# A change to a kernel

A Trainium2 kernel in Tile for eight cores. Each change is traced through the code before it is run; then its result is given, and at the end why.

## The inputs

From the reference program:

~~~python
kernel_name = 'mk_seq_postln_d1_jaxref_r4_e8eba2'
~~~

The reference program's inputs, by name, type and shape, before any split over the cores:

~~~text
L0_attn_x: bfloat16 [1, 4096, 512]
L0_attn_Wq: bfloat16 [512, 512]
L0_attn_Wk: bfloat16 [512, 512]
L0_attn_Wv: bfloat16 [512, 512]
L0_attn_Wg: bfloat16 [512, 512]
L0_attn_Wp: bfloat16 [512, 512]
L0_ffn_W_up: bfloat16 [2048, 512]
L0_ffn_W_gate: bfloat16 [2048, 512]
L0_ffn_W_down: bfloat16 [512, 2048]
~~~

## The kernel

This version passes the check below. Lines that stand in the diff are not repeated here, as marked.

~~~python
import concourse.bass as bass
import concourse.tile as tile
from concourse import mybir
from concourse.libnrt import PhysicalAddress, get_dma_mask_from_physical, logical_to_physical_core_id
AF = mybir.ActivationFunctionType
ALU = mybir.AluOpType
AX = mybir.AxisListType
ET = mybir.EngineType
F32 = mybir.dt.float32
BF16 = mybir.dt.bfloat16
I32 = mybir.dt.int32
MESH = ("core_a", "core_b", "hbm")
GROUPS = [list(range(8))]
RMS_EPS = 1.1920928955078125e-07
LN_EPS = 1e-5
Q_EPS = 1e-8
MAGIC = float(0x5F3759DF)
def input_shard_spec():
    return {
        "L0_attn_x": (None, MESH, None),
        "L0_attn_Wq": (("core_a", "core_b"), "hbm"),
        "L0_attn_Wg": (("core_a", "core_b"), "hbm"),
        "L0_attn_Wp": (("core_a", "core_b"), "hbm"),
        "L0_ffn_W_up": (MESH, None),
        "L0_ffn_W_gate": (MESH, None),
        "L0_ffn_W_down": (None, MESH),
    }
def kernel(tc, ins, outs):
    nc = tc.nc
    x_d = ins["L0_attn_x"]
    out_d = outs[0]
    P = 128
    H = 256
    with (
        tc.sbuf_pool(name="sb", bufs=1) as sb,
# ... lines 36 to 42 stand in the diff
        def mm_tile():
            return pmm.tile([P, 512], F32, name="mm")
        def tp_tile():
            return ptp.tile([P, 1024], BF16, name="tp")
        x_sb = S([P, 4, 512], BF16, "x_sb")
        xv = x_d[0].rearrange("(t p) d -> p t d", p=P)
        wk_nat = S([P, 4, 512], BF16, "wk_nat")
        wv_nat = S([P, 4, 512], BF16, "wv_nat")
        sh_nat = S([P, 3, 256], BF16, "sh_nat")
        wu_nat = S([P, 2, 512], BF16, "wu_nat")
        wg_nat = S([P, 2, 512], BF16, "wgt_nat")
        wd_nat = S([P, 4, 256], BF16, "wd_nat")
        def rows(nm):
            return ins[nm].rearrange("(t p) d -> p t d", p=P)
# ... lines 57 to 92 stand in the diff
        kv_rcv = S([P, 2048], BF16, "kv_rcv")
        pf_loc = S([P, 2048], BF16, "pf_loc")
        pf_rcv = S([P, 2048], BF16, "pf_rcv")
# ... lines 96 to 145 stand in the diff
                nc.vector.tensor_copy(out=xT[:, :, t * P : (t + 1) * P], in_=tp[:, 0:512].rearrange("p (k n) -> p k n", k=4))
# ... lines 147 to 206 stand in the diff
            bcast(sc_all[:], sc_loc[:], 1, repeat="R p c -> S p R c")
            kva = S([P, 2048], BF16, "kva")
            def kv_half(h):
                for kd in range(4):
                    ps = mm_tile()
                    for t in (2 * h, 2 * h + 1):
                        nc.tensor.matmul(ps[:], lhsT=k_sb[:, t, kd * P : (kd + 1) * P], rhs=v_sb[:, t, :], start=t == 2 * h, stop=t == 2 * h + 1)
                    sl = slice(kd * 512, (kd + 1) * 512)
                    if h == 0:
# ... lines 216 to 243 stand in the diff
                    for et in range(2):
# ... lines 245 to 251 stand in the diff
            nc.tensor.matmul(sbp[:, 0:32], lhsT=c_one[:], rhs=sc_all[:].rearrange("p r c -> p (r c)"), start=True, stop=True)
            scl = S([P, 4], F32, "scl")
            thr = S([P, 4], F32, "thr")
            nthr = S([P, 4], F32, "nthr")
            sgd = S([P, 1], F32, "sgd")
            nc.vector.tensor_reduce(out=scl[:], in_=sbp[:, 0:32].rearrange("p (r c) -> p c r", c=4), axis=AX.X, op=ALU.add)
            nc.vector.tensor_scalar(out=scl[:], in0=scl[:], scalar1=Q_EPS, scalar2=None, op0=ALU.add)
# ... lines 259 to 274 stand in the diff
                    nc.tensor.matmul(ps[:], lhsT=qgp_all[:, 2 * ot + kd // 2, i, kd % 2, :], rhs=xnT[:, kd, :], start=kd == 0, stop=kd == 3)
                if i == 0:
                    nc.scalar.activation(out=qT[:, ot, :], in_=ps[:], func=AF.Silu)
                else:
                    nc.scalar.activation(out=tg[:, ot, :], in_=ps[:], func=AF.Tanh, scale=0.5)
            for ot in range(4):
                proj_t(0, ot)
            for h in range(4):
# ... lines 283 to 302 stand in the diff
            for h in range(2):
                ps = mm_tile()
                b = h * H
                for kd in range(4):
                    nc.tensor.matmul(ps[:, 0:H], lhsT=kT[:, kd, b : b + P], rhs=qT[:, kd, b : b + H], start=kd == 0, stop=kd == 3)
                for kd in range(4):
                    nc.tensor.matmul(ps[:, H : H + P], lhsT=kT[:, kd, b + P : b + H], rhs=qT[:, kd, b + P : b + H], start=kd == 0, stop=kd == 3)
# ... lines 310 to 316 stand in the diff
                for pr in range(2):
                    ps = mm_tile()
                    po[h, pr] = ps
                    for e2 in range(2):
                        et = 2 * pr + e2
# ... lines 322 to 401 stand in the diff
                    masks = [get_dma_mask_from_physical(phys[r], phys[0]) for r in range(8)]
                    if rank == 0:
                        cc.wait_inc(s, sum(m.bit_count() for m in masks[1:]), acquire=[o_rcv[t][:]])
                    else:
                        to = PhysicalAddress.from_phys(phys[0], node_id=arm.node_id_4)
                        cc.remote_dma(o_rcv[t][:, rank - 1, :], o_loc[t][:], remote_sem=s, pid=to.pnc, routing_id=to.rid, dma_engine_mask=masks[rank])
                nc.sync.dma_start(out=ov[t][:, 0, :], in_=o_loc[t][:])
                nc.sync.dma_start(out=ov[t][:, 1:8, :], in_=o_rcv[t][:])
~~~

## The check

Each version is built for the chip and then run in the instruction-level simulator with its race detector on. The run must end, and the outputs must be finite and agree with the reference within bounds. A version can fail by a data race, a semaphore race, a deadlock, NaN or inf, wrong values, a read of memory that it has not written, or a refusal by the build. The simulator fills memory that was never written with NaN and refuses most reads of bytes that still belong to an earlier tile. Tile gives a tile its slot at its first write; tiles of one tag take their slots in the order in which the code first writes them, while other ready work may be reordered; a deadlock over slots is found when the kernel is built. The race detector takes semaphore waits and drains, with what follows from them, as order. Queue order serves between TensorE's matmuls and transposes, except in the row-tile case below; on another engine it does not order a compute instruction's write after an earlier compute instruction's read, whatever the distance. It also counts as data races, when nothing orders them, two engines on one PSUM bank and 32-partition quadrant, reads included; two matmuls from different row tiles of one tiling mode into one bank and quadrant; and two Pool instructions in which different Q7 cores both read or both write the same 16 partitions, the cores being counted from each operand's start partition. A wait on an engine's compute instruction covers its earlier compute instructions. Most reads of SBUF or PSUM bytes last written under another tensor's name are refused, padding included.

## Change 1, to the kernel above

~~~diff
--- before.py
+++ after.py
@@ -36,7 +36,7 @@
         tc.sbuf_pool(name="wk", bufs=2) as wk,
         tc.psum_pool(name="ptp", bufs=2) as ptp,
         tc.psum_pool(name="pmm", bufs=6) as pmm,
-        tc.manual_schedule(engines={ET.PE, ET.Activation, ET.DVE, ET.SP}),
+        tc.manual_schedule(engines={ET.PE, ET.Activation, ET.DVE, ET.SP, ET.Pool}),
     ):
         def S(shape, dt, name, tag=None):
             return sb.tile(shape, dt, name=name, tag=tag or name)
@@ -57,36 +57,37 @@
         nc.sync.dma_start(out=x_sb[:, 0:2, :], in_=xv[:, 0:2, :])
         nc.scalar.dma_start(out=wk_nat[:], in_=rows("L0_attn_Wk"))
         nc.sync.dma_start(out=x_sb[:, 2:4, :], in_=xv[:, 2:4, :])
-        nc.sync.dma_start(out=wv_nat[:], in_=rows("L0_attn_Wv"))
         for i, n in enumerate("qgp"):
             nc.sync.dma_start(out=sh_nat[:, i, :], in_=ins[f"L0_attn_W{n}"][:, :])
+        nc.sync.dma_start(out=wv_nat[:], in_=rows("L0_attn_Wv"))
         nc.sync.dma_start(out=wu_nat[:], in_=rows("L0_ffn_W_up"))
         nc.sync.dma_start(out=wg_nat[:], in_=rows("L0_ffn_W_gate"))
         nc.sync.dma_start(out=wd_nat[:], in_=rows("L0_ffn_W_down"))
+        tiny = S([P, 1], F32, "tiny")
+        nc.vector.memset(tiny[:], 0.0)
+        warm = S([P, 512], BF16, "warm")
+        nc.vector.memset(warm[:], 0.0)
+        nc.scalar.activation(out=tiny[:], in_=tiny[:], func=AF.Silu)
         ident = S([P, P], BF16, "ident")
         nc.gpsimd.memset(ident[:], 1.0)
         nc.gpsimd.affine_select(out=ident[:], in_=ident[:], compare_op=ALU.is_equal, fill=0.0, base=0, pattern=[[1, P]], channel_multiplier=-1)
-        warm = S([P, 512], BF16, "warm")
-        nc.vector.memset(warm[:], 0.0)
-        cmask = S([P, 3 * P], BF16, "cmask")
-        nc.gpsimd.memset(cmask[:], 1.0)
-        for b in (0, 2):
-            nc.gpsimd.affine_select(out=cmask[:, b * P : (b + 1) * P], in_=cmask[:, b * P : (b + 1) * P], compare_op=ALU.is_ge, fill=0.0, base=0, pattern=[[1, P]], channel_multiplier=-1)
-        pmat = S([P, P], BF16, "pmat")
-        nc.gpsimd.memset(pmat[:], 0.0)
-        for k in range(1, 8):
-            nc.gpsimd.affine_select(out=pmat[:], in_=pmat[:], compare_op=ALU.not_equal, fill=1.0, base=-16 * k, pattern=[[1, P]], channel_multiplier=-1)
+        ident2 = S([P, P], BF16, "ident2")
+        nc.vector.tensor_scalar(out=ident2[:], in0=ident[:], scalar1=2.0, scalar2=None, op0=ALU.mult)
+        ones = S([P, P], BF16, "ones")
+        nc.vector.memset(ones[:], 1.0)
         c_red = S([P, 16], F32, "c_red")
         nc.vector.memset(c_red[:], 1.0 / (16.0 * 1048576.0))
         c_one = S([16, P], F32, "c_one")
         nc.vector.memset(c_one[:], 1.0)
         sc_loc = S([16, 4], F32, "sc_loc")
         nc.vector.memset(sc_loc[:], 0.0)
+        cmask = S([P, 3 * P], BF16, "cmask")
+        pmat = S([P, P], BF16, "pmat")
         sc_all = S([16, 8, 4], F32, "sc_all")
         qgp_loc = S([P, 3, 2, P], BF16, "qgp_loc")
         qgp_all = S([P, 8, 3, 2, P], BF16, "qgp_all")
-        ug_loc = S([P, 2048], BF16, "ug_loc")
-        ug_all = S([P, 8, 2048], BF16, "ug_all")
+        ug_loc = [S([P, 1024], BF16, f"ug_loc{i}") for i in range(2)]
+        ug_all = [S([P, 8, 1024], BF16, f"ug_all{i}") for i in range(2)]
         dn_loc = S([P, 1024], BF16, "dn_loc")
         dn_all = S([P, 8, 1024], BF16, "dn_all")
         kv_loc = S([P, 2048], BF16, "kv_loc")
@@ -96,50 +97,60 @@
         o_loc = [S([P, 512], BF16, f"o_loc{t}") for t in range(4)]
         o_rcv = [S([P, 7, 512], BF16, f"o_rcv{t}") for t in range(4)]
         for t in range(4):
-            nc.gpsimd.memset(o_rcv[t][:], 0.0)
-        def rsqrt_cols(v, n, tag):
-            y = wk.tile([P, n], F32, name=f"rs_y{tag}", tag=f"rs_y{n}")
-            t = wk.tile([P, n], F32, name=f"rs_t{tag}", tag=f"rs_t{n}")
-            nc.vector.tensor_scalar(out=y[:].bitcast(I32), in0=v.bitcast(I32), scalar1=-0.5, scalar2=MAGIC, op0=ALU.mult, op1=ALU.add)
-            for _ in range(2):
-                nc.vector.tensor_tensor(out=t[:], in0=y[:], in1=y[:], op=ALU.mult)
-                nc.vector.scalar_tensor_tensor(out=t[:], in0=t[:], scalar=-0.5, in1=v, op0=ALU.mult, op1=ALU.mult)
-                nc.vector.scalar_tensor_tensor(out=y[:], in0=t[:], scalar=1.5, in1=y[:], op0=ALU.add, op1=ALU.mult)
-            return y
-        def layernorm(z, dst, tag):
-            st = wk.tile([P, 6], F32, name=f"st{tag}", tag="st")
-            mv = wk.tile([P, 2], F32, name=f"mv{tag}", tag="mv")
-            V = wk.tile([P, 1], F32, name=f"ve{tag}", tag="ve")
-            y = wk.tile([P, 1], F32, name=f"ln_y{tag}", tag="ln_y")
-            t = wk.tile([P, 1], F32, name=f"ln_t{tag}", tag="ln_t")
-            nc.vector.bn_stats(out=st[:], in_=z)
-            nc.vector.bn_aggr(out=mv[:], in_=st[:])
-            nc.vector.tensor_scalar(out=V[:], in0=mv[:, 1:2], scalar1=LN_EPS, scalar2=256.0, op0=ALU.add, op1=ALU.mult)
-            nc.vector.tensor_scalar(out=y[:].bitcast(I32), in0=V[:].bitcast(I32), scalar1=-0.5, scalar2=MAGIC, op0=ALU.mult, op1=ALU.add)
-            for c in (-3.0, -12.0):
-                nc.vector.scalar_tensor_tensor(out=t[:], in0=y[:], scalar=V[:], in1=y[:], op0=ALU.mult, op1=ALU.mult)
-                nc.vector.scalar_tensor_tensor(out=y[:], in0=t[:], scalar=c, in1=y[:], op0=ALU.add, op1=ALU.mult)
-            nc.vector.tensor_scalar(out=dst, in0=z, scalar1=mv[:, 0:1], scalar2=y[:], op0=ALU.subtract, op1=ALU.mult)
+            nc.gpsimd.memset(o_rcv[t][:].rearrange("p r d -> p (r d)").bitcast(F32), 0.0)
+        def layernorm(parts, eps, tag):
+            n = len(parts)
+            mv = wk.tile([P, n, 2], F32, name=f"mv{tag}", tag=f"mv{n}")
+            V = wk.tile([P, n], F32, name=f"ve{tag}", tag=f"ve{n}")
+            y = wk.tile([P, n], F32, name=f"ln_y{tag}", tag=f"ln_y{n}")
+            w = wk.tile([P, n], F32, name=f"ln_t{tag}", tag=f"ln_t{n}")
+            st = [wk.tile([P, len(p), 6], F32, name=f"st{tag}{i}", tag=f"st{len(p)}", bufs=4) for i, p in enumerate(parts)]
+            def stats(i, j):
+                nc.vector.bn_stats(out=st[i][:, j, :], in_=parts[i][j])
+            def seed():
+                for i in range(n):
+                    nc.vector.bn_aggr(out=mv[:, i, :], in_=st[i][:].rearrange("p a b -> p (a b)"))
+                nc.vector.tensor_scalar(out=V[:], in0=mv[:, :, 1], scalar1=eps, scalar2=256.0, op0=ALU.add, op1=ALU.mult)
+                nc.vector.tensor_scalar(out=y[:].bitcast(I32), in0=V[:].bitcast(I32), scalar1=-0.5, scalar2=MAGIC, op0=ALU.mult, op1=ALU.add)
+            def newton(c):
+                for i in range(n):
+                    nc.vector.scalar_tensor_tensor(out=w[:, i : i + 1], in0=y[:, i : i + 1], scalar=V[:, i : i + 1], in1=y[:, i : i + 1], op0=ALU.mult, op1=ALU.mult)
+                for i in range(n):
+                    nc.vector.scalar_tensor_tensor(out=y[:, i : i + 1], in0=w[:, i : i + 1], scalar=c, in1=y[:, i : i + 1], op0=ALU.add, op1=ALU.mult)
+            def bias():
+                nc.vector.scalar_tensor_tensor(out=V[:], in0=mv[:, :, 0], scalar=-1.0, in1=y[:], op0=ALU.mult, op1=ALU.mult)
+            def apply_dve(dst, src, i):
+                nc.vector.tensor_scalar(out=dst, in0=src, scalar1=mv[:, i, 0:1], scalar2=y[:, i : i + 1], op0=ALU.subtract, op1=ALU.mult)
+            def apply_act(dst, src, i):
+                nc.scalar.activation(out=dst, in_=src, func=AF.Identity, scale=y[:, i : i + 1], bias=V[:, i : i + 1])
+            return stats, seed, newton, bias, apply_dve, apply_act
         def tr4(dst_tile, srcs):
             for i, s in enumerate(srcs):
                 nc.tensor.transpose(dst_tile[:, i * P : (i + 1) * P], s, ident[:])
+        def evac(eng, out, in_):
+            if eng == "a":
+                nc.scalar.copy(out=out, in_=in_)
+            else:
+                nc.vector.tensor_copy(out=out, in_=in_)
         with tc.collective(
             replica_groups=GROUPS,
-            shared_outs=[sc_all[:], qgp_all[:], ug_all[:], dn_all[:], kv_rcv[:], pf_rcv[:], *[o[:] for o in o_rcv]],
-            sems=10,
+            shared_outs=[sc_all[:], qgp_all[:], ug_all[0][:], ug_all[1][:], dn_all[:], kv_rcv[:], pf_rcv[:], *[o[:] for o in o_rcv]],
+            sems=11,
         ) as cc:
             sem = list(cc.sems)
             def bcast(dst, src, s, **kw):
                 inc = cc.remote_dma_broadcast_einops(dst, src, remote_sem=sem[s], **kw)
                 cc.wait_inc(sem[s], inc, acquire=[dst])
             wps = mm_tile()
-            for _ in range(7):
+            for _ in range(6):
                 nc.tensor.matmul(wps[:], lhsT=warm[:, 0:P], rhs=warm[:], start=True, stop=True)
             ss = S([P, 4], F32, "ss")
             msq = S([P, 4], F32, "msq")
+            rx = S([P, 4], F32, "rx")
             xT = S([P, 4, 512], BF16, "xT")
             wT = {"k": S([P, 4, 512], BF16, "wkT"), "v": S([P, 4, 512], BF16, "wvT")}
-            rx = []
+            k_sb = S([P, 4, 512], BF16, "k_sb")
+            v_sb = S([P, 4, 512], BF16, "v_sb")
             def x_tr(t):
                 tp = tp_tile()
                 tr4(tp, [x_sb[:, t, kd * P : (kd + 1) * P] for kd in range(4)])
@@ -147,60 +158,73 @@
             def x_sq(t):
                 junk = wk.tile([P, 512], BF16, name="junk")
                 nc.scalar.activation(out=junk[:], in_=x_sb[:, t, :], func=AF.Square, accum_out=ss[:, t : t + 1])
-            def x_r(h):
-                sl = slice(2 * h, 2 * h + 2)
-                nc.vector.tensor_scalar(out=msq[:, sl], in0=ss[:, sl], scalar1=1.0 / 512.0, scalar2=RMS_EPS, op0=ALU.mult, op1=ALU.add)
-                r = rsqrt_cols(msq[:, sl], 2, f"x{h}")
-                rx.extend([r[:, 0:1], r[:, 1:2]])
+            def x_r():
+                w = wk.tile([P, 4], F32, name="rs_t")
+                nc.vector.tensor_scalar(out=msq[:], in0=ss[:], scalar1=1.0 / 512.0, scalar2=RMS_EPS, op0=ALU.mult, op1=ALU.add)
+                nc.vector.tensor_scalar(out=rx[:].bitcast(I32), in0=msq[:].bitcast(I32), scalar1=-0.5, scalar2=MAGIC, op0=ALU.mult, op1=ALU.add)
+                for _ in range(2):
+                    nc.vector.tensor_tensor(out=w[:], in0=rx[:], in1=rx[:], op=ALU.mult)
+                    nc.vector.scalar_tensor_tensor(out=w[:], in0=w[:], scalar=-0.5, in1=msq[:], op0=ALU.mult, op1=ALU.mult)
+                    nc.vector.scalar_tensor_tensor(out=rx[:], in0=w[:], scalar=1.5, in1=rx[:], op0=ALU.add, op1=ALU.mult)
             def w_tr(nm, src, kd, eng):
                 tp = tp_tile()
                 tr4(tp, [src[:, ot, kd * P : (kd + 1) * P] for ot in range(4)])
-                if eng == "a":
-                    nc.scalar.copy(out=wT[nm][:, kd, :], in_=tp[:, 0:512])
-                else:
-                    nc.vector.tensor_copy(out=wT[nm][:, kd, :], in_=tp[:, 0:512])
-            k_sb = S([P, 4, 512], BF16, "k_sb")
-            v_sb = S([P, 4, 512], BF16, "v_sb")
-            def proj(nm, t, dst):
+                evac(eng, wT[nm][:, kd, :], tp[:, 0:512])
+            def proj(nm, t):
                 ps = mm_tile()
                 for kd in range(4):
                     nc.tensor.matmul(ps[:], lhsT=xT[:, kd, t * P : (t + 1) * P], rhs=wT[nm][:, kd, :], start=kd == 0, stop=kd == 3)
-                nc.scalar.activation(out=dst[:, t, :], in_=ps[:], func=AF.Silu, scale=rx[t])
+                return ps
+            def silu(dst, t, ps):
+                nc.scalar.activation(out=dst[:, t, :], in_=ps[:], func=AF.Silu, scale=rx[:, t : t + 1])
             x_sq(0)
             x_sq(1)
             x_tr(0)
             x_tr(1)
-            x_r(0)
-            for kd, e in enumerate("aada"):
+            for kd, e in enumerate("dada"):
                 w_tr("k", wk_nat, kd, e)
             x_sq(2)
             x_sq(3)
+            k0 = proj("k", 0)
             x_tr(2)
             x_tr(3)
-            x_r(1)
-            proj("k", 0, k_sb)
-            proj("k", 1, k_sb)
-            for kd, e in enumerate("ddda"):
-                w_tr("v", wv_nat, kd, e)
-            proj("v", 0, v_sb)
-            proj("v", 1, v_sb)
             tp = tp_tile()
             for i in range(3):
                 for kk in range(2):
                     c = (i * 2 + kk) * P
                     nc.tensor.transpose(tp[:, c : c + P], sh_nat[:, i, kk * P : (kk + 1) * P], ident[:])
-            nc.vector.tensor_copy(out=qgp_loc[:].rearrange("p a k o -> p (a k o)"), in_=tp[:, 0:768])
+            nc.scalar.copy(out=qgp_loc[:].rearrange("p a k o -> p (a k o)"), in_=tp[:, 0:768])
             bcast(qgp_all[:].rearrange("p r a k o -> p r (a k o)"), qgp_loc[:].rearrange("p a k o -> p (a k o)"), 0, repeat="R p f -> S p R f")
+            nc.gpsimd.memset(cmask[:], 1.0)
+            for b in (0, 2):
+                nc.gpsimd.affine_select(out=cmask[:, b * P : (b + 1) * P], in_=cmask[:, b * P : (b + 1) * P], compare_op=ALU.is_ge, fill=0.0, base=0, pattern=[[1, P]], channel_multiplier=-1)
+            nc.gpsimd.memset(pmat[:], 0.0)
+            for k in range(1, 8):
+                nc.gpsimd.affine_select(out=pmat[:], in_=pmat[:], compare_op=ALU.not_equal, fill=1.0, base=-16 * k, pattern=[[1, P]], channel_multiplier=-1)
+            x_r()
+            k1 = proj("k", 1)
+            w_tr("v", wv_nat, 0, "d")
+            w_tr("v", wv_nat, 1, "a")
+            silu(k_sb, 0, k0)
+            k2 = proj("k", 2)
+            silu(k_sb, 1, k1)
+            w_tr("v", wv_nat, 2, "d")
+            w_tr("v", wv_nat, 3, "d")
+            k3 = proj("k", 3)
+            silu(k_sb, 2, k2)
+            silu(k_sb, 3, k3)
+            for t in range(4):
+                silu(v_sb, t, proj("v", t))
+            dg = S([P, 512], BF16, "dg")
+            rb = S([P, 512], BF16, "rb")
+            xnT = S([P, 4, 512], BF16, "xnT")
+            for t in range(4):
+                nc.vector.tensor_scalar(out=dg[:, t * P : (t + 1) * P], in0=ident[:], scalar1=rx[:, t : t + 1], scalar2=None, op0=ALU.mult)
+            rps = mm_tile()
+            nc.tensor.matmul(rps[:], lhsT=ones[:], rhs=dg[:], start=True, stop=True)
             ssw = S([P, 3], F32, "ssw")
             for i, w in enumerate((wu_nat, wg_nat, wd_nat)):
                 nc.vector.tensor_reduce(out=ssw[:, i : i + 1], in_=w[:].rearrange("p a b -> p (a b)"), axis=AX.X, op=ALU.add, apply_absolute_value=True)
-            proj("k", 2, k_sb)
-            proj("k", 3, k_sb)
-            proj("v", 2, v_sb)
-            proj("v", 3, v_sb)
-            xn = S([P, 4, 512], BF16, "xn")
-            for t in range(4):
-                nc.vector.tensor_scalar(out=xn[:, t, :], in0=x_sb[:, t, :], scalar1=rx[t], scalar2=None, op0=ALU.mult)
             scp = mm_tile()
             nc.tensor.matmul(scp[:16, 0:3], lhsT=c_red[:], rhs=ssw[:], start=True, stop=True)
             nc.vector.tensor_copy(out=sc_loc[:, 0:3], in_=scp[:16, 0:3])
@@ -216,28 +240,21 @@
                         nc.scalar.copy(out=kva[:, sl], in_=ps[:])
                     else:
                         nc.vector.tensor_tensor(out=kv_loc[:, sl], in0=ps[:], in1=kva[:, sl], op=ALU.add)
+            nc.scalar.copy(out=rb[:], in_=rps[:])
+            for kd in range(4):
+                nc.vector.tensor_tensor(out=xnT[:, kd, :], in0=xT[:, kd, :], in1=rb[:], op=ALU.mult)
             kv_half(0)
-            xnT = S([P, 4, 512], BF16, "xnT")
-            for t in range(4):
-                tp = tp_tile()
-                tr4(tp, [xn[:, t, kd * P : (kd + 1) * P] for kd in range(4)])
-                dst = xnT[:, :, t * P : (t + 1) * P]
-                src = tp[:, 0:512].rearrange("p (k n) -> p k n", k=4)
-                if t % 2:
-                    nc.vector.tensor_copy(out=dst, in_=src)
-                else:
-                    nc.scalar.copy(out=dst, in_=src)
             kv_half(1)
             bcast(kv_rcv[:], kv_loc[:], 2, rearrange="R (S i) f -> S (R i) f", sizes={"S": 8})
-            ugT = S([P, 2, 4, 256], BF16, "ugT")
-            dT = S([P, 2, 512], BF16, "dT")
+            ugT = S([P, 2, 2, 512], BF16, "ugT")
+            dT = S([P, 1024], BF16, "dT")
             def ffn_tr(i):
                 tp = tp_tile()
                 if i < 2:
                     w = (wu_nat, wg_nat)[i]
-                    for kd in range(4):
-                        for et in range(2):
-                            c = (kd * 2 + et) * P
+                    for et in range(2):
+                        for kd in range(4):
+                            c = (et * 4 + kd) * P
                             nc.tensor.transpose(tp[:, c : c + P], w[:, et, kd * P : (kd + 1) * P], ident[:])
                     nc.scalar.copy(out=ugT[:, i].rearrange("p k e -> p (k e)"), in_=tp[:])
                 else:
@@ -245,7 +262,7 @@
                         for dt_ in range(4):
                             c = (et * 4 + dt_) * P
                             nc.tensor.transpose(tp[:, c : c + P], wd_nat[:, dt_, et * P : (et + 1) * P], ident[:])
-                    nc.scalar.copy(out=dT[:].rearrange("p k e -> p (k e)"), in_=tp[:])
+                    nc.scalar.copy(out=dT[:], in_=tp[:])
             ffn_tr(0)
             ffn_tr(1)
             sbp = mm_tile()
@@ -259,16 +276,19 @@
             nc.vector.tensor_scalar(out=thr[:], in0=scl[:], scalar1=0.5, scalar2=None, op0=ALU.mult)
             nc.vector.tensor_scalar(out=nthr[:], in0=scl[:], scalar1=-0.5, scalar2=None, op0=ALU.mult)
             nc.vector.tensor_tensor(out=sgd[:], in0=scl[:, 1:2], in1=scl[:, 2:3], op=ALU.mult)
-            def tern(i):
-                dst = (ug_loc[:, 0:1024], ug_loc[:, 1024:2048], dn_loc[:])[i]
-                src = (ugT[:, 0].rearrange("p k e -> p (k e)"), ugT[:, 1].rearrange("p k e -> p (k e)"), dT[:].rearrange("p k e -> p (k e)"))[i]
-                neg = wk.tile([P, 1024], BF16, name="neg")
+            def tern(dst, src, i, n):
+                pos = wk.tile([P, n], BF16, name="pos", tag=f"pos{n}")
+                neg = wk.tile([P, n], BF16, name="neg", tag=f"neg{n}")
+                nc.vector.tensor_scalar(out=pos[:], in0=src, scalar1=thr[:, i : i + 1], scalar2=None, op0=ALU.is_gt)
                 nc.vector.tensor_scalar(out=neg[:], in0=src, scalar1=nthr[:, i : i + 1], scalar2=None, op0=ALU.is_lt)
-                nc.vector.scalar_tensor_tensor(out=dst, in0=src, scalar=thr[:, i : i + 1], in1=neg[:], op0=ALU.is_gt, op1=ALU.subtract)
-            tern(0)
+                nc.vector.tensor_tensor(out=dst, in0=pos[:], in1=neg[:], op=ALU.subtract)
+            kT = S([P, 4, 512], BF16, "kT", tag="wkT")
+            def k_tr(t, eng):
+                tp = tp_tile()
+                tr4(tp, [k_sb[:, t, kd * P : (kd + 1) * P] for kd in range(4)])
+                evac(eng, kT[:, :, t * P : (t + 1) * P], tp[:, 0:512].rearrange("p (k n) -> p k n", k=4))
             qT = S([P, 4, 512], BF16, "qT")
             tg = S([P, 4, 512], BF16, "tg")
-            kT = S([P, 4, 512], BF16, "kT", tag="xn")
             def proj_t(i, ot):
                 ps = mm_tile()
                 for kd in range(4):
@@ -283,20 +303,14 @@
                 ps = mm_tile()
                 sl = slice(h * 512, (h + 1) * 512)
                 nc.tensor.matmul(ps[:], lhsT=pmat[:], rhs=kv_rcv[:, sl], start=True, stop=True)
-                if h % 2 == 0:
-                    nc.vector.tensor_copy(out=pf_loc[:, sl], in_=ps[:])
-                else:
-                    nc.scalar.copy(out=pf_loc[:, sl], in_=ps[:])
+                evac("da"[h % 2], pf_loc[:, sl], ps[:])
             bcast(pf_rcv[:], pf_loc[:], 3, rearrange="R (S i) f -> S (R i) f", sizes={"S": 8})
-            tern(1)
-            bcast(ug_all[:], ug_loc[:], 4, repeat="R p f -> S p R f")
             for t in range(4):
-                tp = tp_tile()
-                tr4(tp, [k_sb[:, t, kd * P : (kd + 1) * P] for kd in range(4)])
-                nc.vector.tensor_copy(out=kT[:, :, t * P : (t + 1) * P], in_=tp[:, 0:512].rearrange("p (k n) -> p k n", k=4))
-            ffn_tr(2)
-            tern(2)
-            bcast(dn_all[:], dn_loc[:], 5, repeat="R p f -> S p R f")
+                k_tr(t, "da"[t % 2])
+            for et in range(2):
+                for i in range(2):
+                    tern(ug_loc[et][:, i * 512 : (i + 1) * 512], ugT[:, i, et], i, 512)
+                bcast(ug_all[et][:], ug_loc[et][:], 4 + et, repeat="R p f -> S p R f")
             for ot in range(4):
                 proj_t(1, ot)
             sT = []
@@ -310,7 +324,7 @@
                 s = S([P, 3 * P], BF16, f"sT{h}")
                 nc.vector.tensor_tensor(out=s[:], in0=ps[:, 0 : 3 * P], in1=cmask[:], op=ALU.mult)
                 sT.append(s)
-            og = S([P, 4, 512], BF16, "og")
+            og = S([P, 4, 512], BF16, "og", tag="kv_loc")
             pf2 = S([P, 2048], BF16, "pf2")
             po = {}
             def pv(h):
@@ -322,80 +336,132 @@
                         c = e2 * H
                         nc.tensor.matmul(ps[:, c : c + H], lhsT=v_sb[:, 2 * h, et * P : (et + 1) * P], rhs=sT[h][:, 0:H], start=e2 == 0, stop=False)
                         nc.tensor.matmul(ps[:, c + P : c + H], lhsT=v_sb[:, 2 * h + 1, et * P : (et + 1) * P], rhs=sT[h][:, H : H + P], start=False, stop=False)
-            def inter(h):
+            def inter(h, pr):
                 st = (pf_rcv, pf2)[h]
-                for pr in range(2):
-                    ps = po[h, pr]
-                    for e2 in range(2):
-                        et = 2 * pr + e2
-                        c = e2 * H
-                        for kd in range(4):
-                            nc.tensor.matmul(ps[:, c : c + H], lhsT=st[:, kd * 512 + et * P : kd * 512 + (et + 1) * P], rhs=qT[:, kd, h * H : (h + 1) * H], start=False, stop=e2 == 1 and kd == 3)
-                    nc.vector.scalar_tensor_tensor(
-                        out=og[:, 2 * pr : 2 * pr + 2, h * H : (h + 1) * H],
-                        in0=tg[:, 2 * pr : 2 * pr + 2, h * H : (h + 1) * H],
-                        scalar=1.0,
-                        in1=ps[:].rearrange("p (e n) -> p e n", e=2),
-                        op0=ALU.add,
-                        op1=ALU.mult,
-                    )
+                ps = po[h, pr]
+                for e2 in range(2):
+                    et = 2 * pr + e2
+                    c = e2 * H
+                    for kd in range(4):
+                        nc.tensor.matmul(ps[:, c : c + H], lhsT=st[:, kd * 512 + et * P : kd * 512 + (et + 1) * P], rhs=qT[:, kd, h * H : (h + 1) * H], start=False, stop=e2 == 1 and kd == 3)
+            def gate(h, pr):
+                nc.vector.scalar_tensor_tensor(
+                    out=og[:, 2 * pr : 2 * pr + 2, h * H : (h + 1) * H],
+                    in0=tg[:, 2 * pr : 2 * pr + 2, h * H : (h + 1) * H],
+                    scalar=1.0,
+                    in1=po[h, pr][:].rearrange("p (e n) -> p e n", e=2),
+                    op0=ALU.add,
+                    op1=ALU.mult,
+                )
             x1 = S([P, 4, 512], BF16, "x1", tag="wv_nat")
             x1T = S([P, 4, 512], BF16, "x1T", tag="wk_nat")
             def out_proj(t):
                 ps = mm_tile()
+                nc.tensor.matmul(ps[:], lhsT=ident2[:], rhs=x_sb[:, t, :], start=True, stop=False)
                 for et in range(4):
-                    nc.tensor.matmul(ps[:], lhsT=og[:, et, t * P : (t + 1) * P], rhs=qgp_all[:, et // 2 :: 2, 2, et % 2, :], start=et == 0, stop=et == 3)
-                z = wk.tile([P, 512], F32, name="z")
-                nc.vector.scalar_tensor_tensor(out=z[:], in0=ps[:], scalar=0.5, in1=x_sb[:, t, :], op0=ALU.mult, op1=ALU.add)
-                layernorm(z[:], x1[:, t, :], f"a{t}")
-            def x1_tr(t):
+                    nc.tensor.matmul(ps[:], lhsT=og[:, et, t * P : (t + 1) * P], rhs=qgp_all[:, et // 2 :: 2, 2, et % 2, :], start=False, stop=et == 3)
+                return ps
+            def x1_tr(t, eng):
                 tp = tp_tile()
                 tr4(tp, [x1[:, t, kd * P : (kd + 1) * P] for kd in range(4)])
-                nc.scalar.copy(out=x1T[:, :, t * P : (t + 1) * P], in_=tp[:, 0:512].rearrange("p (k n) -> p k n", k=4))
+                evac(eng, x1T[:, :, t * P : (t + 1) * P], tp[:, 0:512].rearrange("p (k n) -> p k n", k=4))
+            nc.vector.tensor_tensor(out=pf2[:], in0=pf_rcv[:], in1=kva[:], op=ALU.add)
             pv(0)
-            nc.vector.tensor_tensor(out=pf2[:], in0=pf_rcv[:], in1=kva[:], op=ALU.add)
-            inter(0)
             pv(1)
-            inter(1)
-            out_proj(0)
-            out_proj(1)
-            out_proj(2)
-            out_proj(3)
-            x1_tr(0)
-            x1_tr(1)
+            for pr in range(2):
+                inter(0, pr)
+                gate(0, pr)
+            z0 = out_proj(0)
+            z1 = out_proj(1)
+            stats, seed, newton, bias, ap_dve, ap_act = layernorm([[z0[:]], [z1[:]]], 4.0 * LN_EPS, "a")
+            stats(0, 0)
+            stats(1, 0)
+            inter(1, 0)
+            seed()
+            gate(1, 0)
+            inter(1, 1)
+            newton(-3.0)
+            gate(1, 1)
+            newton(-12.0)
+            bias()
+            ap_act(x1[:, 0, :], z0[:], 0)
+            ap_dve(x1[:, 1, :], z1[:], 1)
+            ffn_tr(2)
+            z2 = out_proj(2)
+            x1_tr(0, "d")
+            z3 = out_proj(3)
+            x1_tr(1, "d")
+            stats, seed, newton, bias, ap_dve, ap_act = layernorm([[z2[:]], [z3[:]]], 4.0 * LN_EPS, "b")
+            stats(0, 0)
+            stats(1, 0)
+            seed()
+            newton(-3.0)
+            newton(-12.0)
+            bias()
+            ap_act(x1[:, 2, :], z2[:], 0)
+            ap_dve(x1[:, 3, :], z3[:], 1)
             hT = [S([P, 4, 512], BF16, f"hT{i}", tag=n) for i, n in enumerate(("wkT", "wvT", "xT", "xnT"))]
-            def up_gate(e, lo, hi):
-                R, et = e // 2, e % 2
+            def up_gate(j, lo, hi):
+                R, et = j % 8, j // 8
                 n = hi - lo
                 pu = mm_tile()
-                pg = mm_tile()
-                for i, ps in enumerate((pu, pg)):
+                if n <= H:
+                    pg, gu = pu[:, n : 2 * n], pu[:, 0:n]
+                else:
+                    pg_ = mm_tile()
+                    pg, gu = pg_[:, 0:n], pu[:, 0:n]
+                for i, ps in enumerate((gu, pg)):
                     for kd in range(4):
-                        off = i * 1024 + kd * 256 + et * P
-                        nc.tensor.matmul(ps[:, 0:n], lhsT=ug_all[:, R, off : off + P], rhs=x1T[:, kd, lo:hi], start=kd == 0, stop=kd == 3)
+                        off = (i * 4 + kd) * P
+                        nc.tensor.matmul(ps, lhsT=ug_all[et][:, R, off : off + P], rhs=x1T[:, kd, lo:hi], start=kd == 0, stop=kd == 3)
                 su = wk.tile([P, 512], BF16, name="su")
-                nc.scalar.activation(out=su[:, 0:n], in_=pu[:, 0:n], func=AF.Silu, scale=scl[:, 0:1])
-                nc.vector.tensor_tensor(out=hT[e // 4][:, e % 4, lo:hi], in0=pg[:, 0:n], in1=su[:, 0:n], op=ALU.mult)
-            NA = 4
-            for e in range(NA - 1):
-                up_gate(e, 0, H)
-            x1_tr(2)
-            x1_tr(3)
+                nc.scalar.activation(out=su[:, 0:n], in_=gu, func=AF.Silu, scale=scl[:, 0:1])
+                nc.vector.scalar_tensor_tensor(out=hT[j // 4][:, j % 4, lo:hi], in0=pg, scalar=sgd[:], in1=su[:, 0:n], op0=ALU.mult, op1=ALU.mult)
+            NA = 6
+            for j in range(NA - 1):
+                up_gate(j, 0, H)
+            x1_tr(2, "a")
+            x1_tr(3, "a")
             up_gate(NA - 1, 0, H)
-            for e in range(NA, 16):
-                up_gate(e, 0, 512)
-            for e in range(NA):
-                up_gate(e, H, 512)
+            for c in (0, 512):
+                tern(dn_loc[:, c : c + 512], dT[:, c : c + 512], 2, 512)
+            bcast(dn_all[:], dn_loc[:], 6, repeat="R p f -> S p R f")
+            for j in range(NA, 16):
+                up_gate(j, 0, 512)
+            for j in range(NA):
+                up_gate(j, H, 512)
+            def down(ps, t, lo, hi, first):
+                for n, j in enumerate(range(16)):
+                    R, et = j % 8, j // 8
+                    nc.tensor.matmul(ps, lhsT=hT[j // 4][:, j % 4, t * P : (t + 1) * P], rhs=dn_all[:, R, et * 512 + lo : et * 512 + hi], start=first and n == 0, stop=n == 15)
             ov = out_d[0].rearrange("(r t p) d -> t p r d", r=8, p=P)
             for t in range(4):
-                ps = mm_tile()
-                for e in range(16):
-                    R, et = e // 2, e % 2
-                    nc.tensor.matmul(ps[:], lhsT=hT[e // 4][:, e % 4, t * P : (t + 1) * P], rhs=dn_all[:, R, et * 512 : (et + 1) * 512], start=e == 0, stop=e == 15)
-                z = wk.tile([P, 512], F32, name="z")
-                nc.vector.scalar_tensor_tensor(out=z[:], in0=ps[:], scalar=sgd[:], in1=x1[:, t, :], op0=ALU.mult, op1=ALU.add)
-                layernorm(z[:], o_loc[t][:], f"f{t}")
-                s = sem[6 + t]
+                if t < 3:
+                    ps = mm_tile()
+                    down(ps[:], t, 0, 512, True)
+                    z = wk.tile([P, 512], F32, name="z")
+                    nc.vector.tensor_tensor(out=z[:], in0=ps[:], in1=x1[:, t, :], op=ALU.add)
+                    parts = [z[:]]
+                else:
+                    parts = []
+                    for c in (0, H):
+                        ps = mm_tile()
+                        nc.tensor.matmul(ps[:, 0:H], lhsT=ident[:], rhs=x1[:, t, c : c + H], start=True, stop=False)
+                        down(ps[:, 0:H], t, c, c + H, False)
+                        parts.append(ps[:, 0:H])
+                stats, seed, newton, bias, ap_dve, ap_act = layernorm([parts], LN_EPS, f"f{t}")
+                for i in range(len(parts)):
+                    stats(0, i)
+                seed()
+                newton(-3.0)
+                newton(-12.0)
+                if t < 3:
+                    ap_dve(o_loc[t][:], z[:], 0)
+                else:
+                    bias()
+                    ap_dve(o_loc[t][:, 0:H], parts[0], 0)
+                    ap_act(o_loc[t][:, H:512], parts[1], 0)
+                s = sem[7 + t]
                 for arm in tc.SwitchCoreId([ET.Pool], n=512):
                     rank = arm.logical % 8
                     phys = [logical_to_physical_core_id(arm.logical - rank + r, node_id_4=arm.node_id_4, trn_type="TRN2") for r in range(8)]
~~~

### Trace

1. The diff, hunk by hunk.
 - `manual_schedule` gains `ET.Pool`.
 - DMA order: `sh_nat` moves before `wv_nat`. New tiles are `tiny`, `ident2` and `ones`. `cmask` and `pmat` are filled later, on Pool. `ug_loc` and `ug_all` are split by `et`.
 - `o_rcv` memset goes through an F32 view. `layernorm` becomes closures over n columns. `sems=11`. `rx` becomes one [P,4] tile.
 - Projections are reordered; `proj` returns its PSUM tile and `silu` comes later.
 - `xn` and its transposes are replaced by `dg`, `rps`, `rb` and a multiply.
 - `ugT` layout becomes (et, kd); `tern` takes 512 columns; `kT` takes tag `wkT`; `k_tr` is new.
 - `og` takes tag `kv_loc`. `gate` is split from `inter`. `out_proj` leaves z in PSUM.
 - `up_gate` indexes by j and packs two groups into one bank when n is 256. `dn` is broadcast later on sem 6. The last output tile is split in halves.

2. Pool order and the collectives. If Pool carries the sends and waits in code order, does a wait block a send that some peer needs? Sends run 0 (qgp), 1 (sc), 2 (kv), 3 (pf), 4 and 5 (ug), 6 (dn), then 7..10. On 0 to 6 each core sends s before it waits for s. Send 2 needs `kv_loc`, which needs no received data. Send 3 needs `pmat` (filled after bcast 0) and `kv_rcv` (wait 2). Sends 4 and 5 need `scl`, from `sc_all` (wait 1). Send 6 follows `up_gate(5)` on DVE, and j = 0..5 gives et = 0, so it needs only wait 4. No send needs a later wait. The last index is `sem[7 + t]` = 10, within 11.

3. `cmask` and `pmat`. First readers are the `sT` multiply and the `pmat` matmul, both later in code than the fills. The fill and each `affine_select` start at partition 0, so every Q7 core stays on its own partitions. Closed.

4. x and k/v start. DVE order: evacuations of x0, x1, k-weights 0 and 2, x2, x3, then `x_r`, then v0. ACT order: squares 0 and 1, k1, k3, squares 2 and 3, the `qgp_loc` copy, v1, then `silu(k_sb, 0, k0)`. `x_r` needs all four squares, and ACT issues them without waiting on `rx`. On `ptp` (two slots) the tiles come x0, x1, k0..k3, x2, x3, sh, v0..v3, and each evacuation comes in that order on its engine. On `pmm`, wps and k0..k3 take five of six slots; k0 is read by `silu` before the v projections need its place. No circular wait.

5. `rx` values. The same seed and two Newton steps run over [P,4]; columns 0..3 are all written before `silu` reads `rx[:, t : t + 1]`. Correct.

6. `xnT`. Block t of `dg` is diag(rx of token tile t). `ones`.T @ `dg` puts rx of token n in every row of column n. `rb` is [P,512] over tokens, and `xT[:, kd, :]` has tokens along the free dimension, so the product is the normalised transpose. The cost is one bf16 rounding of rx, below half a percent, on q and the gate. This is comparable with the other bf16 roundings. `rps` holds a bank until the ACT copy, while only `scp` is added. Closed.

7. `kT` on tag `wkT`: wkT's last reader is `proj("k", 3)`, long before `k_tr(0)`. Later `hT[0]` takes the same slot; its first write at `up_gate(0)` follows the score matmuls. The xT slot is last read by the `xnT` multiplies, the xnT slot by `proj_t(1, ot)`.

8. `og` on `kv_loc`: can `gate(0, 0)` overwrite bytes that a remote send still reads? `gate` needs `inter(0, 0)`, which reads `pf_rcv`. That is filled by all eight cores, each of which first waited for its whole `kv_rcv`, our part of `kv_loc` included. The send has thus been read before any `og` write, by data flow, beside Tile's own release. `out_proj(0)` and `out_proj(1)` read columns 0..255, written by `gate(0, 0)` (et 0, 1) and `gate(0, 1)` (et 2, 3). Columns 256..511 are written before `out_proj(2)`.

9. PSUM slots there: po00, po01, po10, po11, z0 and z1 fill six. z2 takes a slot freed by `gate(0, 0)`, z3 one freed by `gate(0, 1)`. Both gates precede z0's stats on DVE. PE after z1 runs `inter(1, *)`, whose tiles are already held; `gate(1, 1)` precedes z2 in code. `up_gate(0)` takes po10's slot. `x1_tr(0)` on PE waits for `ap_act`, which waits for the Newton steps on DVE, which wait for nothing after `x1_tr(0)`. No cycle.

10. Layernorm algebra. z = 2x + A by `ident2` and four og matmuls, only the first with `start=True`. The old form was x + A/2, so the variance is four times larger and `4.0 * LN_EPS` matches. Newton: with V = 256(var+eps), (t − 3)y gives −2 times a Newton step, and (t − 12)y then gives 16 times the next, the inverse root of var+eps. `bias` sets V to −mean·y after the last Newton read of V, and `Identity` then applies y·z + V. z0 is read by ACT and z1 by DVE, in separate banks. `st1` has four buffers for two tiles in each of a and b. Each instruction has at most one tensor from PSUM.

11. `up_gate` with n = 256: `gu` is columns 0..255, `pg` 256..511 of one bank. The `pg` group's first matmul clears written-bits over the bank; does that hurt `gu`? The Trainium skill's PSUM page says `first_mm` clears bits and leaves the data, and the `gu` group is already complete. Does ACT read `gu` while PE writes `pg`? The code issues all eight matmuls before the `Silu`, and the same-bank tracking serialises two engines within a tensor. DVE reads `pg` only after `su` is written by ACT, so those two also do not collide. With n = 512 two tiles are used.

12. FFN indices. `ugT[:, i, et]` has kd·128 + e; it goes to `ug_loc[et]` at i·512; the read offset `(i * 4 + kd) * P` agrees. j = 0 gives (0,0), j = 6 (6,0), j = 15 (7,1). `down` uses the same pair with `et * 512 + lo`, which matches `dT`'s (et·4 + dt)·128. All 16 j write `hT` columns 0..511 before `down`. `sgd` moves from the z step into `hT`, so `down` yields the scaled sum, and x1 is added unscaled in both the DVE and the identity-matmul form.

13. Last tile: `start=True` on the x1 matmul, then `down(..., False)` accumulates, stopping at n = 15. Halves use separate tiles. Two 6-wide stats of equal count enter `bn_aggr` as 12 values. ACT reads half 1, DVE half 0.

14. Small operands: `o_rcv` as F32 is 3584/2 = 1792 elements, exact. `tiny` is written before its in-place `Silu`. Space: `xn` and `og` no longer have their own 4 KiB; `dg`, `rb`, `ident2` and `ones` add 2.5 KiB, so pressure does not rise.

15. Weighing: no fault was found. The riskiest new access is `og` over `kv_loc`, closed by the dependence of `gate` on `pf_rcv`; next is the shared bank in `up_gate`, closed by all matmuls preceding the `Silu`. The remaining doubt is Pool under manual order. The forecast is a pass.

Verdict before the run: it passes the check (chance of passing: 83 in 100).

### Result

The version passed the check.

## Why change 1 passed

A near version failed with a data race:

~~~text
concourse.bass_interp.WorkerRaceCondition: Worker process crashed during simulation: 1 (exit code 1)
Worker 1 raised bass_rust.RaceCondition: Multi-core race on o_rcv1_163: prior op issued by core 0, current op issued by core 6 (detected on core 0)
WRITE(o_rcv1_163) without proper synchronization with prior op WRITE(o_rcv1_163) which is core 0 Pool instruction #20, but this WRITE is only synchronized with core 0 Pool instructions through #19.
Prior Instruction I-281 :  PL Memset out=[dt.float32@o_rcv1_163_set:[[1792, 128], [1, 1792]]] mode=Const constant=0  update:S[Pool_88]++1 layer=timed_kernel
[cut]
~~~

From that version to this one:

~~~diff
--- before.py
+++ after.py
@@ -97,5 +97,5 @@
         o_loc = [S([P, 512], BF16, f"o_loc{t}") for t in range(4)]
         o_rcv = [S([P, 7, 512], BF16, f"o_rcv{t}") for t in range(4)]
-        def clear(t):
+        for t in range(4):
             nc.gpsimd.memset(o_rcv[t][:].rearrange("p r d -> p (r d)").bitcast(F32), 0.0)
         def layernorm(parts, eps, tag):
@@ -142,11 +142,4 @@
                 inc = cc.remote_dma_broadcast_einops(dst, src, remote_sem=sem[s], **kw)
                 cc.wait_inc(sem[s], inc, acquire=[dst])
-            clear(0)
-            nc.gpsimd.memset(cmask[:], 1.0)
-            for b in (0, 2):
-                nc.gpsimd.affine_select(out=cmask[:, b * P : (b + 1) * P], in_=cmask[:, b * P : (b + 1) * P], compare_op=ALU.is_ge, fill=0.0, base=0, pattern=[[1, P]], channel_multiplier=-1)
-            nc.gpsimd.memset(pmat[:], 0.0)
-            for k in range(1, 8):
-                nc.gpsimd.affine_select(out=pmat[:], in_=pmat[:], compare_op=ALU.not_equal, fill=1.0, base=-16 * k, pattern=[[1, P]], channel_multiplier=-1)
             wps = mm_tile()
             for _ in range(6):
@@ -203,6 +196,10 @@
             nc.scalar.copy(out=qgp_loc[:].rearrange("p a k o -> p (a k o)"), in_=tp[:, 0:768])
             bcast(qgp_all[:].rearrange("p r a k o -> p r (a k o)"), qgp_loc[:].rearrange("p a k o -> p (a k o)"), 0, repeat="R p f -> S p R f")
-            clear(1)
-            clear(2)
+            nc.gpsimd.memset(cmask[:], 1.0)
+            for b in (0, 2):
+                nc.gpsimd.affine_select(out=cmask[:, b * P : (b + 1) * P], in_=cmask[:, b * P : (b + 1) * P], compare_op=ALU.is_ge, fill=0.0, base=0, pattern=[[1, P]], channel_multiplier=-1)
+            nc.gpsimd.memset(pmat[:], 0.0)
+            for k in range(1, 8):
+                nc.gpsimd.affine_select(out=pmat[:], in_=pmat[:], compare_op=ALU.not_equal, fill=1.0, base=-16 * k, pattern=[[1, P]], channel_multiplier=-1)
             x_r()
             k1 = proj("k", 1)
@@ -233,5 +230,4 @@
             nc.vector.tensor_copy(out=sc_loc[:, 0:3], in_=scp[:16, 0:3])
             bcast(sc_all[:], sc_loc[:], 1, repeat="R p c -> S p R c")
-            clear(3)
             kva = S([P, 2048], BF16, "kva")
             def kv_half(h):
~~~

A place where a small edit breaks this version is the clearing of the receive buffers. `nc.gpsimd.memset(o_rcv[t][:].rearrange("p r d -> p (r d)").bitcast(F32), 0.0)` stays in `for t in range(4):`, ahead of `with tc.collective(`, whose `shared_outs` contains `*[o[:] for o in o_rcv]`. All four clears also precede the first broadcast. The baseline had its bf16 memsets in the same place.

The near version turned the loop into `def clear(t):` and issued `clear(1)` and `clear(2)` after broadcast 0, and `clear(3)` after broadcast 1. Its message names core 0's memset of `o_rcv1` as Pool instruction #20, while core 6's write is ordered only through #19. The printed pattern, 1792 FP32 values per partition, is the one `bitcast(F32)` gives 7 × 512 bf16 values.

The deciding rule, from the message, is that a peer's write into this buffer must be ordered after the local memset. Instruction #19 is the Pool instruction just before this clear, and `clear(0)` and the mask fills stand between the collective's opening and it, so the opening alone does not explain that number. A clear issued after #19 is not in the Pool progress that reached the peers; the message does not name the link that carried that progress. `cc.wait_inc` on core 0 cannot supply that order: it executes nothing by default, and it holds this core's later accesses to the acquired buffer, not a peer's write.

A late memset could erase received output on a chip (not run).

The trace in hindsight. The forecast was right, but no step decided the point the near version exposes: step 14 counted 1792 elements correctly and did not ask what orders the four clears before the peers' writes. One clause is too narrow: step 2 says that send 6 "needs only wait 4", but `up_gate(5)` also rests, through `x1T`, on `qgp_all` (wait 0) and `pf_rcv` (wait 3); that no send needs a later wait still holds. Step 2 rested on a guess, "If Pool carries the sends and waits in code order"; by default `cc.wait_inc` holds no engine, and its conclusion of no cycle survives. Step 11 leaned on the same-bank tracking. Step 15 named `og` over `kv_loc` as riskiest; the near run shows that the clears deserved that place. The pass settles the doubts of steps 2, 8 and 9 about deadlock and reuse for the simulator, and nothing about the chip.

To carry over. When an edit moves or rewrites the clearing of a buffer that other cores write remotely, check that the clear still precedes the collective's opening and first send, since a later local clear may have no order against a peer's write.
